# A change to a kernel

A Trainium2 kernel in raw Bass. Each change is traced through the code before it is run; then its result is given, and at the end why.

## The inputs

From the reference program:

~~~python
kernel_name = 'mk_xattn_seq_d2_seqx_r8_2ecdf2'
~~~

The reference program's inputs, by name, type and shape:

~~~text
x: float32 [64, 128, 128]
ctx_1024: float32 [64, 77, 128]
mask_Bx1xSxS2_ff0: float32 [64, 1, 128, 77]
mask_1x1xSxS2_ff0: float32 [1, 1, 128, 77]
mask_1xSxS2_bk1: bool [1, 128, 77]
L0_xattn_ln1_w: float32 [128]
L0_xattn_ln2_w: float32 [128]
L0_xattn_Wq: float32 [128, 1024]
L0_xattn_Wk: float32 [128, 256]
L0_xattn_Wv: float32 [128, 256]
L0_xattn_Wo: float32 [1024, 128]
L0_xattn_Wgate: float32 [128, 512]
L0_xattn_Wup: float32 [128, 512]
L0_xattn_Wdown: float32 [512, 128]
L1_xattn_position_encoding: float32 [1, 512, 128]
L1_xattn_content_bias: float32 [16, 64]
L1_xattn_position_bias: float32 [16, 64]
L1_xattn_segment_encoding: float32 [2, 16, 64]
L1_xattn_segment_bias: float32 [16, 64]
L1_xattn_Wq: float32 [128, 16, 64]
L1_xattn_Wk: float32 [128, 16, 64]
L1_xattn_Wv: float32 [128, 16, 64]
L1_xattn_Wr: float32 [128, 16, 64]
L1_xattn_Wo: float32 [128, 16, 64]
L1_xattn_ln1_gamma: float32 [128]
L1_xattn_ln1_beta: float32 [128]
L1_xattn_W1: float32 [128, 512]
L1_xattn_b1: float32 [512]
L1_xattn_W2: float32 [512, 128]
L1_xattn_b2: float32 [128]
L1_xattn_ln2_gamma: float32 [128]
L1_xattn_ln2_beta: float32 [128]
~~~

## The kernel

This version passes the check below. Parts that the changes do not touch are left out, as marked.

~~~python
from contextlib import ExitStack
import concourse.bass as bass
from concourse import mybir
F32 = mybir.dt.float32
U8 = mybir.dt.uint8
ALU = mybir.AluOpType
ACT = mybir.ActivationFunctionType
AX = mybir.AxisListType
B, S, C, H = 64, 128, 77, 128
NH, D = 16, 64
CC = NH // 2
GKV = 4
FF = 512
FC = FF // 128
J = S + C - 1
CW1 = C + 1
VW = D + 1
# ... lines 18 to 23 left out
def at_least(eng, sem, value):
    if isinstance(value, int) and value <= 0:
        return
    eng.wait_ge(sem, value)
def upto_last(count):
    return min(count, B) if isinstance(count, int) else count
# ... lines 30 to 35 left out
def by_pairs(eng, first, end, step):
    with eng.Fori(first // 2, end // 2) as half:
        for k in range(2):
            step(2 * half + (first % 2 + k), (first + k) % 2)
# ... lines 40 to 43 left out
def layer0(nc, d, x1T, ident, ps, halfneg):
    with ExitStack() as ctx:
# ... lines 46 to 53 left out
        wd = sb("wd", [128, FC, H])
# ... lines 55 to 57 left out
        XC = [sb(f"XC{p}", [128, 2, H]) for p in range(2)]
        XT = [sb(f"XT{p}", [128, S]) for p in range(2)]
        CT = [sb(f"CT{p}", [128, C]) for p in range(2)]
# ... lines 61 to 65 left out
        rstd = [sb(f"rstd{p}", [128, 2]) for p in range(2)]
# ... lines 67 to 70 left out
        VA = [sb(f"VA{p}", [C, GKV, VW]) for p in range(2)]
        QA = sb("QA", [128, NH, D])
        QB = sb("QB", [128, NH, D])
        QT = sb("QT", [128, CC, S])
# ... lines 75 to 81 left out
        XP = sb("XP", [128, H])
# ... lines 83 to 90 left out
        HT = sb("HT", [128, FC, S])
# ... lines 92 to 99 left out
        q_parts, q_roped, k_parts, k_roped = sem("q_parts"), sem("q_roped"), sem("k_parts"), sem("k_roped")
        qt_ready, kt_ready, qt_out, kt_out = sem("qt_ready"), sem("kt_ready"), sem("qt_out"), sem("kt_out")
        s_ready, s_masked, s_max, s_centred, p_ready = (sem(n) for n in ("s_ready", "s_masked", "s_max", "s_centred", "p_ready"))
        pt_ready, pt_out, pt_out_v = sem("pt_ready"), sem("pt_out"), sem("pt_out_v")
        pv_ready, sum_inv, a_ready = sem("pv_ready"), sem("sum_inv"), sem("a_ready")
        at_ready, at_out, wo_ready, xp_ready = sem("at_ready"), sem("at_out"), sem("wo_ready"), sem("xp_ready")
        sq2_ready, mean2_ready, rstd2_ready, hn_ready = (sem(n) for n in ("sq2_ready", "mean2_ready", "rstd2_ready", "hn_ready"))
        hnt_ready, hnt_out, gate_ready, up_ready = (sem(n) for n in ("hnt_ready", "hnt_out", "gate_ready", "up_ready"))
        tanh_ready, silu_ready, ht_ready = sem("tanh_ready"), sem("silu_ready"), sem("ht_ready")
        down_ready, x1t_out = sem("down_ready"), sem("x1t_out")
# ... lines 110 to 112 left out
        def _(sp):
            def load(b, p):
# ... lines 115 to 120 left out
                sp.dma_start(XT[p][:, :], d["xT"][b, :, :]).then_inc(x_in[p], 16)
                sp.dma_start(CT[p][:, :], d["ctxT"][:, b, :]).then_inc(x_in[p], 16)
# ... lines 123 to 133 left out
            sp.dma_start(wd[:, :, :], d["wd"]).then_inc(w_in, 16)
# ... lines 135 to 140 left out
            by_pairs(sp, 2, B, both)
        @block.tensor
        def _(pe):
            def project(f, p):
                at_least(pe, x_in[p], 40 * (f - p) + 80)
                at_least(pe, s_masked, 2 * f)
                for k in range(2):
                    mm = nc.tensor.matmul(ps[:, k, :], XT[p][:, :], wq[:, k * 512:(k + 1) * 512], start=True, stop=True)
                mm.then_inc(q_ready, 1)
            def project_kv(f, p):
                at_least(pe, xp_ready, f - 1)
# ... lines 152 to 158 stand in the diff
                for g, bank in enumerate((3, 4, 5, 7)):
                    for n in range(4 * g, 4 * g + 4):
                        mm = nc.tensor.transpose(ps[0:C, bank, (n % 4) * S:(n % 4 + 1) * S], P[:, n, :], ident[:, :])
                    mm.then_inc(pt_ready, 1)
            def transpose_normed(e):
                pe.wait_ge(hn_ready, e + 1)
                nc.tensor.transpose(ps[:, 6, 0:S], HN[:, :], ident[:, :]).then_inc(hnt_ready, 1)
            def gate_up(e):
                pe.wait_ge(hnt_out, e + 1)
                for k in range(FC):
                    mm = nc.tensor.matmul(ps[:, 6, k * S:(k + 1) * S], wgu[:, k * 128:(k + 1) * 128], HNT[:, :],
                                          start=True, stop=True)
                mm.then_inc(gate_ready, 1)
                at_least(pe, pt_out_v, upto_last(e + 2))
                for k in range(FC):
                    mm = nc.tensor.matmul(ps[:, 7, k * S:(k + 1) * S], wgu[:, FF + k * 128:FF + (k + 1) * 128], HNT[:, :],
                                          start=True, stop=True)
                mm.then_inc(up_ready, 1)
            def weigh_values(m, p):
                pe.wait_ge(pt_out, 3 * (m + 1))
                pe.wait_ge(pt_out_v, m + 1)
                for k, (a, z) in enumerate(BANKS):
                    for n in range(a, z):
                        g = n // 4
# ... lines 183 to 210 stand in the diff
                                                  KT[64 * u:64 * u + 64, k, :], start=True, stop=True)
                    mm.then_inc(s_ready, 1)
            def transpose_attn(m):
                pe.wait_ge(a_ready, 3 * (m + 1))
                for k in range(2):
                    for c in range(4 * k, 4 * k + 4):
                        mm = nc.tensor.transpose(ps[:, 3 + k, (c % 4) * S:(c % 4 + 1) * S],
                                                 A[:, c * 128:(c + 1) * 128], ident[:, :])
# ... lines 219 to 227 stand in the diff
                    mm = nc.tensor.matmul(ps[:, 2, 0:H], AT[:, c, :], wo[:, c, :], start=(c == 0), stop=(c == CC - 1))
                mm.then_inc(wo_ready, 1)
            def step(t, p, front=True, mid=True, end=True):
# ... lines 231 to 252 stand in the diff
            pe.wait_ge(w_scaled, 3)
            step(-1, 1, mid=False, end=False)
            step(0, 0, end=False)
            step(1, 1)
            step(2, 0)
            by_pairs(pe, 3, B - 1, step)
# ... lines 259 to 261 left out
        def _(act):
            def kv_evict(f, p):
# ... lines 264 to 267 left out
                nc.scalar.activation(KS[:, :], ps[0:C, 2, 0:GKV * D], ACT.Copy, scale=rstd[p][0:C, 1:2])
                nc.scalar.activation(VA[p][:, :, 0:D], ps[0:C, 2, GKV * D:].rearrange("c (g d) -> c g d", g=GKV),
                                     ACT.Copy, scale=rstd[p][0:C, 1:2]).then_inc(kv_out, 1)
            def probs_evict(m):
                for g, bank in enumerate((3, 4, 5)):
# ... lines 273 to 275 left out
                    nc.scalar.copy(PT[:, 4 * g:4 * g + 4, :], ps[0:C, bank, :].rearrange("c (n q) -> c n q", n=4)).then_inc(pt_out, 1)
            def normed_evict(e):
                act.wait_ge(hnt_ready, e + 1)
                at_least(act, up_ready, e)
                nc.scalar.copy(HNT[:, :], ps[:, 6, 0:S]).then_inc(hnt_out, 1)
            def tanh(e):
# ... lines 282 to 294 stand in the diff
                    nc.scalar.activation(P[:, 8 * k:8 * k + 8, :], P[:, 8 * k:8 * k + 8, :], ACT.Exp).then_inc(p_ready, 1)
            def attn_evict(m):
                at_least(act, wo_ready, m)
                for k in range(2):
                    act.wait_ge(at_ready, 2 * m + k + 1)
# ... lines 300 to 320 stand in the diff
            step(-1, 1, mid=False, end=False)
            step(0, 0, end=False)
            step(1, 1)
            step(2, 0)
            by_pairs(act, 3, B - 1, step)
# ... lines 326 to 328 left out
        def _(dve):
            def mean_squares(f, p):
                at_least(dve, x_in[p], 40 * (f - p) + 80)
                at_least(dve, summed, f)
                nc.vector.tensor_tensor(sq[:, :, :], XC[p][:, :, :], XC[p][:, :, :], ALU.mult).then_inc(squared, 1)
                dve.wait_ge(squared, f + 1)
                nc.vector.tensor_reduce(ss[:, :], sq[:, :, :], AX.X, ALU.add).then_inc(summed, 1)
                dve.wait_ge(summed, f + 1)
                at_least(dve, rstd_ready, f)
                nc.vector.tensor_scalar(ms[:, :], ss[:, :], 1.0 / H, EPS0, ALU.mult, ALU.add).then_inc(mean_ready, 1)
            def scaled_rope(f, p):
                dve.wait_ge(rstd_ready, f + 1)
                at_least(dve, q_parts, f)
                nc.vector.tensor_scalar(rope_s[:, :], rope_q[:, :], rstd[p][:, 0:1], None, ALU.mult).then_inc(rope_s_ready, 1)
            def rope(f):
# ... lines 344 to 350 left out
                nc.vector.tensor_tensor(QB[:, :, D // 2:], q[:, :, 0:D // 2], bcast_mid(rope_s[:, D + D // 2:], NH),
                                        ALU.mult).then_inc(q_parts, 1)
            def probs_evict(m):
                dve.wait_ge(pt_ready, 4 * (m + 1))
                at_least(dve, pv_ready, m)
                nc.vector.tensor_copy(PT[:, 12:16, :], ps[0:C, 7, :].rearrange("c (n q) -> c n q", n=4)).then_inc(pt_out_v, 1)
            def silu(e):
                dve.wait_ge(tanh_ready, e + 1)
                at_least(dve, ht_ready, e)
                nc.vector.scalar_tensor_tensor(SG[:, :], TH[:, :], 1.0, ps[:, 6, :], ALU.add, ALU.mult).then_inc(silu_ready, 1)
                dve.wait_ge(silu_ready, e + 1)
                dve.wait_ge(up_ready, e + 1)
                at_least(dve, down_ready, e)
                nc.vector.tensor_tensor(HT[:, :, :].rearrange("p k q -> p (k q)"), SG[:, :], ps[:, 7, :], ALU.mult).then_inc(ht_ready, 1)
            def normalise(m):
                dve.wait_ge(pv_ready, m + 1)
                at_least(dve, a_ready, 3 * m)
                for k, (a, z) in enumerate(BANKS):
                    o = ps[:, 3 + k, 0:(z - a) * VW].rearrange("p (n d) -> p n d", d=VW)
                    nc.vector.reciprocal(RS[:, a:z].unsqueeze(2), o[:, :, D:VW]).then_inc(sum_inv, 1)
                at_least(dve, at_ready, 2 * m)
                for k, (a, z) in enumerate(BANKS):
                    o = ps[:, 3 + k, 0:(z - a) * VW].rearrange("p (n d) -> p n d", d=VW)
                    dve.wait_ge(sum_inv, 3 * m + k + 1)
                    nc.vector.tensor_tensor(A[:, a * D:z * D].rearrange("p (n d) -> p n d", d=D), o[:, :, 0:D],
                                            bcast_last(RS[:, a:z], D), ALU.mult).then_inc(a_ready, 1)
            def mask_max(f, p):
                at_least(dve, pt_ready, 4 * f)
                at_least(dve, s_centred, 2 * f)
                for k in range(2):
                    dve.wait_ge(s_ready, 2 * f + k + 1)
# ... lines 382 to 384 left out
                    nc.vector.tensor_tensor(P[:, 8 * k:8 * k + 8, :].rearrange("p (k n) c -> p k n c", k=2), sc, mk,
                                            ALU.add).then_inc(s_masked, 1)
                for k in range(2):
                    dve.wait_ge(s_masked, 2 * f + k + 1)
                    nc.vector.tensor_reduce(MX[:, 8 * k:8 * k + 8], P[:, 8 * k:8 * k + 8, :], AX.X, ALU.max).then_inc(s_max, 1)
            def residual_norm(m, p):
# ... lines 391 to 393 left out
                nc.vector.tensor_tensor(XP[:, :], ps[:, 2, 0:H], XR[p][:, :], ALU.add).then_inc(xp_ready, 1)
                dve.wait_ge(xp_ready, m + 1)
                nc.vector.tensor_tensor(sq2[:, :], XP[:, :], XP[:, :], ALU.mult).then_inc(sq2_ready, 1)
                dve.wait_ge(sq2_ready, 2 * m + 1)
                nc.vector.tensor_reduce(ss2[:, :], sq2[:, :], AX.X, ALU.add).then_inc(sq2_ready, 1)
                dve.wait_ge(sq2_ready, 2 * m + 2)
                nc.vector.tensor_scalar(ms2[:, :], ss2[:, :], 1.0 / H, EPS0, ALU.mult, ALU.add).then_inc(mean2_ready, 1)
# ... lines 401 to 403 left out
            def step(t, p, front=True, mid=True, end=True, more=True):
                if front:
                    rope(t + 1)
                if mid:
                    probs_evict(t)
                if end:
                    silu(t - 1)
                if mid:
                    normalise(t)
                if front:
                    mask_max(t + 1, 1 - p)
                    if more:
                        mean_squares(t + 2, p)
                if mid:
                    residual_norm(t, p)
                if front and more:
                    scaled_rope(t + 2, p)
            for p in range(2):
                last = nc.vector.memset(XC[p][:, :, :], 0.0)
            last.then_inc(pads, 1)
            for p in range(2):
                last = nc.vector.memset(VA[p][:, :, :], 1.0)
# ... lines 426 to 475 left out
            def step(t, p, front=True, mid=True, more=True):
                if front:
                    rope_keys(t + 1)
                    rope_sum(t + 1)
                    centre(t + 1)
                    if more:
                        rstd_x(t + 2, p)
                if mid:
                    rstd_mlp(t)
# ... lines 485 to 494 left out
def prepare1(nc, d, t, ident, ones, ps):
    MT, GM, WT, U, DW, DC, ctxT = t["MT"], t["GM"], t["WT"], t["U"], t["DW"], t["DC"], t["ctxT"]
# ... lines 497 to 633 left out
def position_terms(nc, t, bd, x1T, ps):
    GM, WT, U = t["GM"], t["WT"], t["U"]
    with ExitStack() as ctx:
# ... lines 637 to 643 left out
        stored = [sem(f"stored{p}") for p in range(2)]
# ... lines 645 to 650 left out
        def _(act):
            def step(k, p):
                at_least(act, g_ready, 3 * (k - 1))
                nc.scalar.copy(xq[p][:, :, :], x1T[:, :, bass.ds(2 * k, 2)].rearrange("p b s -> p s b")).then_inc(xq_ready, 1)
            loop(act, step)
        @block.tensor
        def _(pe):
            def step(k, p):
                pe.wait_ge(xq_ready, k + 1)
                at_least(pe, w_added, 3 * (k - 1))
                for g, (a, z) in enumerate(BANKS):
                    nc.tensor.matmul(ps[:, 3 * p + g, 0:(z - a) * CW1], xq[p][:, :, :].rearrange("p s b -> p (s b)"),
                                     GM[:, a:z, bass.ds(S - 2 - 2 * k, CW1)], start=True, stop=True).then_inc(g_ready, 1)
            loop(pe, step)
        @block.vector
        def _(dve):
            def step(k, p):
                at_least(dve, stored[p], 16 * (k - p))
                for g, (a, z) in enumerate(BANKS):
                    dve.wait_ge(g_ready, 3 * k + g + 1)
                    nc.vector.tensor_tensor(ev[p][:, a:z, :], ps[:, 3 * p + g, 0:(z - a) * CW1].rearrange("p (n c) -> p n c", c=CW1),
                                            WT[:, a:z, bass.ds(S - 2 - 2 * k, CW1)], ALU.add).then_inc(w_added, 1)
            loop(dve, step)
        @block.gpsimd
        def _(pool):
            def step(k, p):
                pool.wait_ge(w_added, 3 * k + 3)
                nc.gpsimd.tensor_tensor(ev[p][:, :, :], ev[p][:, :, :], U[:, :, :], ALU.add).then_inc(u_added, 1)
            loop(pool, step)
        @block.sync
        def _(sp):
            def step(k, p):
                dma_after(sp, u_added, k + 1)
                for s in range(2):
                    sp.dma_start(bd[:, 2 * k + s, :], ev[p][64 * s:64 * s + 64, :, :].rearrange("b n c -> b (n c)")).then_inc(stored[p], 16)
            loop(sp, step)
            for p in range(2):
                sp.wait_ge(stored[p], 32 * (S // 4))
def layer1(nc, d, t, bd, out, x1T, ident, ps, halfneg):
    MT, DW, DC, ctxT = t["MT"], t["DW"], t["DC"], t["ctxT"]
    with ExitStack() as ctx:
# ... lines 692 to 695 left out
        wv = sb("wv", [128, NH * D])
# ... lines 697 to 700 left out
        rows = sb("rows", [128, 5, H])
# ... lines 702 to 704 left out
        XT = [sb(f"XT{p}", [128, S]) for p in range(2)]
        CT = [sb(f"CT{p}", [128, C]) for p in range(2)]
        BD = [sb(f"BD{p}", [128, NH, CW1]) for p in range(2)]
        DS = sb("DS", [128, NH])
        T = sb("T", [128, NH, C])
        Z = sb("Z", [128, NH, 2, C])
        X1 = [sb(f"X1{p}", [128, H]) for p in range(2)]
        VA = [sb(f"VA{p}", [C, NH, VW]) for p in range(2)]
        P = sb("P", [128, NH, C])
        MX = sb("MX", [128, NH])
        PT = sb("PT", [C, NH, S])
        RS = sb("RS", [128, NH])
        A = sb("A", [128, NH * D])
        AT = sb("AT", [128, CC, S])
        Y = sb("Y", [128, 2, H])
        st = sb("st", [128, 2, 6])
        mv = sb("mv", [128, 2, 2])
        ve = sb("ve", [128, 2])
        rs = sb("rs", [128, 2])
        NRM = sb("NRM", [128, 2, H])
        Z1 = sb("Z1", [128, H])
        ZB = sb("ZB", [128, H])
        ZT = sb("ZT", [128, S])
        HT = sb("HT", [128, FC, S])
        OUT = [sb(f"OUT{p}", [128, H]) for p in range(2)]
        w_in, pads = sem("w_in"), sem("pads")
        bd_in = [sem(f"bd_in{p}") for p in range(2)]
# ... lines 732 to 739 stand in the diff
        @block.sync
        def _(sp):
            def load(b, p):
# ... lines 743 to 749 left out
            for tile, n in ((wv, "wv1"), (w1, "w1"), (b1, "b1"), (seg8, "seg"), (nm, "cmask")):
# ... lines 751 to 753 left out
            sp.dma_start(rows[:, :, :], d["rows"].partition_broadcast(128)).then_inc(w_in, 16)
            def step(b, p):
                load(b, p)
                store(b - 2, p)
            def store(b, p):
                dma_after(sp, e["out_ready"], b + 1)
                sp.dma_start(out[b, :, :], OUT[p][:, :]).then_inc(stored[p], 16)
            by_pairs(sp, 2, B, step)
            store(B - 2, 0)
            store(B - 1, 1)
            for p in range(2):
# ... lines 765 to 775 stand in the diff
                for k in range(3):
                    if part == 1:
                        pe.wait_ge(e["z_out"], 3 * f + k + 1)
# ... lines 779 to 782 left out
                                              ctxT[:, bass.ds(f, 2), :].rearrange("p b c -> p (b c)"), start=True, stop=True)
                    mm.then_inc(e["z_ready"], 1)
            def transpose_probs(m):
# ... lines 786 to 792 stand in the diff
                        mm = nc.tensor.transpose(ps[0:C, bank, (n % 4) * S:(n % 4 + 1) * S], P[:, n, :], ident[:, :])
                    mm.then_inc(e["pt_ready"], 1)
            def transpose_normed(b):
                pe.wait_ge(e["z1_ready"], b + 1)
                nc.tensor.transpose(ps[:, 6, 0:S], Z1[:, :], ident[:, :]).then_inc(e["zt_ready"], 1)
            def up(b):
                pe.wait_ge(e["zt_out"], b + 1)
                for k in range(FC):
                    mm = nc.tensor.matmul(ps[:, 6, k * S:(k + 1) * S], w1[:, k * 128:(k + 1) * 128], ZT[:, :], start=True, stop=True)
                mm.then_inc(e["h_ready"], 1)
            def weigh_values(m, p):
                pe.wait_ge(e["pt_out"], 3 * (m + 1))
                pe.wait_ge(e["pt_out_v"], m + 1)
                for k, (a, z) in enumerate(BANKS):
                    for n in range(a, z):
                        mm = nc.tensor.matmul(ps[:, 3 + k, (n - a) * VW:(n - a + 1) * VW], PT[:, n, :], VA[p][:, n, :],
# ... lines 809 to 821 stand in the diff
                    pe.wait_ge(e["z_out"], 3 * f + 6)
                else:
                    pe.wait_ge(e["s_added"], 3 * f)
                for k, (a, z) in enumerate(BANKS):
                    nc.tensor.matmul(ps[:, k, 0:(z - a) * C], XT[p][:, :], Z[:, a:z, p, :],
                                     start=True, stop=True).then_inc(e["s_ready"], 1)
            def transpose_attn(m):
                pe.wait_ge(e["a_ready"], 3 * (m + 1))
                for k in range(2):
                    for c in range(4 * k, 4 * k + 4):
                        mm = nc.tensor.transpose(ps[:, 3 + k, (c % 4) * S:(c % 4 + 1) * S], A[:, c * 128:(c + 1) * 128], ident[:, :])
                    mm.then_inc(e["at_ready"], 1)
            def down(b):
                pe.wait_ge(e["ht_out"], b + 1)
                for k in range(FC):
                    mm = nc.tensor.matmul(ps[:, 5, 0:H], HT[:, k, :], w2[:, k, :], start=(k == 0), stop=(k == FC - 1))
# ... lines 838 to 850 stand in the diff
                    transpose_probs(t)
                if front and p == 1:
                    fold_context(t + 1, 1)
                if end:
                    transpose_normed(t - 1)
                    up(t - 1)
# ... lines 857 to 864 stand in the diff
                    down(t - 1)
# ... lines 866 to 882 stand in the diff
                if part == 0:
                    at_least(act, e["s_ready"], 3 * f)
                for k in range(3 * part, 3 * part + 3):
                    a, z = Z_HEADS[k]
                    act.wait_ge(e["z_ready"], 3 * f + k + 1)
                    nc.scalar.copy(Z[:, a:z, :, :].rearrange("p n b c -> p (n b c)"), ps[:, k % 3, 0:(z - a) * 2 * C]) \
                        .then_inc(e["z_out"], 1)
            def probs_evict(m):
                for g, bank in enumerate((3, 4, 5)):
# ... lines 892 to 894 left out
                    nc.scalar.copy(PT[:, 4 * g:4 * g + 4, :], ps[0:C, bank, :].rearrange("c (n q) -> c n q", n=4)).then_inc(e["pt_out"], 1)
            def normed_evict(b):
                act.wait_ge(e["zt_ready"], b + 1)
                at_least(act, e["h_ready"], b)
                nc.scalar.copy(ZT[:, :], ps[:, 6, 0:S]).then_inc(e["zt_out"], 1)
            def relu(b):
                act.wait_ge(e["h_ready"], b + 1)
                at_least(act, e["down_ready"], b)
                for k in range(FC):
                    last = nc.scalar.activation(HT[:, k, :], ps[:, 6, k * S:(k + 1) * S], ACT.Relu, bias=b1[:, k:k + 1])
                last.then_inc(e["ht_out"], 1)
            def values_evict(f, p):
# ... lines 907 to 913 stand in the diff
                    nc.scalar.activation(P[:, a:z, :], P[:, a:z, :], ACT.Exp).then_inc(e["p_ready"], 1)
            def attn_evict(m):
                at_least(act, e["wo_ready"], m)
                for k in range(2):
# ... lines 918 to 925 stand in the diff
                    fold_evict(t + 1, 1)
# ... lines 927 to 939 stand in the diff
            fetch(0, 0)
            step(-1, 1, mid=False, end=False)
            step(0, 0, end=False)
            step(1, 1)
            step(2, 0)
            by_pairs(act, 3, B - 3, step)
            step(B - 3, 1)
            step(B - 2, 0, more=False)
            step(B - 1, 1, front=False)
# ... lines 949 to 960 stand in the diff
                nc.vector.tensor_copy(PT[:, 12:16, :], ps[0:C, 7, :].rearrange("c (n q) -> c n q", n=4)).then_inc(e["pt_out_v"], 1)
            def normalise(m):
                dve.wait_ge(e["pv_ready"], m + 1)
                at_least(dve, e["a_ready"], 3 * m)
                for k, (a, z) in enumerate(BANKS):
                    o = ps[:, 3 + k, 0:(z - a) * VW].rearrange("p (n d) -> p n d", d=VW)
                    nc.vector.reciprocal(RS[:, a:z].unsqueeze(2), o[:, :, D:VW]).then_inc(e["sum_inv"], 1)
                at_least(dve, e["at_ready"], 2 * m)
                for k, (a, z) in enumerate(BANKS):
                    o = ps[:, 3 + k, 0:(z - a) * VW].rearrange("p (n d) -> p n d", d=VW)
                    dve.wait_ge(e["sum_inv"], 3 * m + k + 1)
                    nc.vector.tensor_tensor(A[:, a * D:z * D].rearrange("p (n d) -> p n d", d=D), o[:, :, 0:D],
                                            bcast_last(RS[:, a:z], D), ALU.mult).then_inc(e["a_ready"], 1)
            def add_max(f):
# ... lines 975 to 977 left out
                for k, (a, z) in enumerate(BANKS):
                    dve.wait_ge(e["s_ready"], 3 * f + k + 1)
                    nc.vector.tensor_tensor(P[:, a:z, :], ps[:, k, 0:(z - a) * C].rearrange("p (n c) -> p n c", c=C),
                                            T[:, a:z, :], ALU.add).then_inc(e["s_added"], 1)
                for k, (a, z) in enumerate(BANKS):
                    dve.wait_ge(e["s_added"], 3 * f + k + 1)
                    nc.vector.tensor_reduce(MX[:, a:z], P[:, a:z, :], AX.X, ALU.max).then_inc(e["s_max"], 1)
# ... lines 985 to 991 stand in the diff
                nc.vector.bn_stats(st[:, k, :], Y[:, k, :]).then_inc(stat, 1)
                dve.wait_ge(stat, 2 * b + 1)
                dve.nop(nofuse=True)
# ... lines 995 to 1037 stand in the diff
        def _(pool):
            def terms(f, p):
                pool.wait_ge(e["ds_ready"], f + 1)
                at_least(pool, e["s_added"], 3 * f)
                nc.gpsimd.tensor_tensor(T[:, :, :], bcast_mid(seg[:, :], NH), bcast_last(DS[:, :], C), ALU.mult).then_inc(e["t_seg"], 1)
                pool.wait_ge(e["t_seg"], f + 1)
                nc.gpsimd.tensor_tensor(T[:, :, :], T[:, :, :], bcast_mid(nm[:, :], NH), ALU.add).then_inc(e["t_mask"], 1)
# ... lines 1045 to 1085 stand in the diff
            return ctx.enter_context(nc.sbuf_tensor(name, shape, dt))
        ps = ctx.enter_context(nc.psum_tensor("ps", [128, 8, BANK], F32))
        bd = nc.dram_tensor("bd_scratch", [B, S, NH * CW1], F32, kind="Internal").ap()
        ident = sb("ident", [128, 128])
        ones = sb("ones", [128, 128])
        halfneg = sb("halfneg", [128, 2])
        x1T = sb("x1T", [128, B, S])
        c_in = ctx.enter_context(nc.semaphore("c_in"))
        with nc.Block() as block:
            @block.sync
            def _(sp):
                sp.dma_start(ident[:, :], d["ident"]).then_inc(c_in, 16)
# ... lines 1098 to 1104 left out
        with nc.sbuf_tensor("GM", [128, NH, J], F32) as GM, nc.sbuf_tensor("WT", [128, NH, J], F32) as WT, \
                nc.sbuf_tensor("U", [128, NH, CW1], F32) as U:
# ... lines 1107 to 1162 left out
~~~

## The check

Each version is built for the chip and then run in the instruction-level simulator with its race detector on. The run must end, and the outputs must be finite and agree with the reference within bounds. A version can fail by a data race, a semaphore race, a deadlock, NaN or inf, wrong values, a read of memory that it has not written, or a refusal by the build. The simulator fills memory that was never written with NaN and refuses most reads of bytes that still belong to an earlier tile.

## Change 1, to the kernel above

~~~diff
--- before.py
+++ after.py
@@ -152,7 +152,6 @@
                 nc.tensor.matmul(ps[0:C, 2, :], CT[p][:, :], wkv[:, :], start=True, stop=True).then_inc(kv_ready, 1)
             def transpose_probs(m):
                 at_least(pe, at_out, 2 * m)
-                at_least(pe, x1t_out, m - 1)
                 at_least(pe, a_ready, 3 * m)
                 at_least(pe, s_masked, 2 * (m + 1))
                 pe.wait_ge(p_ready, 2 * (m + 1))
@@ -183,28 +182,31 @@
                         mm = nc.tensor.matmul(ps[:, 3 + k, (n - a) * VW:(n - a + 1) * VW], PT[:, n, :], VA[p][:, g, :],
                                               start=True, stop=True)
                 mm.then_inc(pv_ready, 1)
-            def transpose_qk(f):
-                at_least(pe, silu_ready, f - 1)
-                at_least(pe, ht_ready, f - 1)
-                if isinstance(f, int) and f < 2:
-                    at_least(pe, pt_out_v, f)
-                    at_least(pe, xp_ready, f - 1)
-                pe.wait_ge(q_roped, f + 1)
-                for k in range(2):
-                    for c in range(4 * k, 4 * k + 4):
-                        mm = nc.tensor.transpose(ps[:, 6 + k, (c % 4) * S:(c % 4 + 1) * S],
-                                                 QA[:, 2 * c:2 * c + 2, :].rearrange("q u d -> q (u d)"), ident[:, :])
-                    mm.then_inc(qt_ready, 1)
+            def transpose_k(f):
                 pe.wait_ge(kv_out, f + 1)
                 pe.wait_ge(k_roped, f + 1)
                 for a in range(2):
                     mm = nc.tensor.transpose(ps[:, 2, a * C:(a + 1) * C], KA[:, a * 128:(a + 1) * 128], ident[0:C, 0:C])
                 mm.then_inc(kt_ready, 1)
+            def transpose_q(f, k):
+                if k == 0:
+                    at_least(pe, silu_ready, f - 1)
+                    if isinstance(f, int) and f < 2:
+                        at_least(pe, s_masked, 2 * f)
+                        at_least(pe, pt_out_v, f)
+                    pe.wait_ge(q_roped, f + 1)
+                else:
+                    at_least(pe, ht_ready, f - 1)
+                for c in range(4 * k, 4 * k + 4):
+                    mm = nc.tensor.transpose(ps[:, 6 + k, (c % 4) * S:(c % 4 + 1) * S],
+                                             QA[:, 2 * c:2 * c + 2, :].rearrange("q u d -> q (u d)"), ident[:, :])
+                mm.then_inc(qt_ready, 1)
             def scores(f):
-                pe.wait_ge(qt_out, 2 * (f + 1))
                 pe.wait_ge(kt_out, f + 1)
                 pe.wait_ge(q_parts, f + 1)
+                at_least(pe, x1t_out, f - 1)
                 for k in range(2):
+                    pe.wait_ge(qt_out, 2 * f + k + 1)
                     for i in range(4):
                         for u in range(2):
                             mm = nc.tensor.matmul(ps[:, S_BANKS[2 * k + u], i * C:(i + 1) * C], QT[64 * u:64 * u + 64, 4 * k + i, :],
@@ -219,9 +221,11 @@
                     mm.then_inc(at_ready, 1)
             def down(e):
                 pe.wait_ge(ht_ready, e + 1)
+                at_least(pe, q_parts, upto_last(e + 3))
+                at_least(pe, s_masked, 2 * upto_last(e + 2))
                 for k in range(FC):
-                    nc.tensor.matmul(ps[:, 5, 0:S], wd[:, k, :], HT[:, k, :], start=(k == 0), stop=False)
-                nc.tensor.matmul(ps[:, 5, 0:S], XP[:, :], ident[:, :], start=False, stop=True).then_inc(down_ready, 1)
+                    nc.tensor.matmul(ps[:, 0, 0:S], wd[:, k, :], HT[:, k, :], start=(k == 0), stop=False)
+                nc.tensor.matmul(ps[:, 0, 0:S], XP[:, :], ident[:, :], start=False, stop=True).then_inc(down_ready, 1)
             def project_out(m):
                 pe.wait_ge(at_out, 2 * (m + 1))
                 for c in range(CC):
@@ -231,22 +235,24 @@
                 if front:
                     project(t + 1, 1 - p)
                     project_kv(t + 1, 1 - p)
+                if end:
+                    transpose_normed(t - 1)
                 if mid:
                     transpose_probs(t)
                 if end:
-                    transpose_normed(t - 1)
                     gate_up(t - 1)
                 if mid:
                     weigh_values(t, p)
                 if front:
-                    transpose_qk(t + 1)
+                    transpose_k(t + 1)
+                    transpose_q(t + 1, 0)
+                if end:
+                    down(t - 1)
+                if front:
+                    transpose_q(t + 1, 1)
                     scores(t + 1)
                 if mid:
                     transpose_attn(t)
-                if end:
-                    if mid:
-                        pe.wait_ge(a_ready, 3 * (t + 1))
-                    down(t - 1)
                 if mid:
                     project_out(t)
             pe.wait_ge(w_in, 16 * NW)
@@ -282,13 +288,13 @@
                 act.wait_ge(gate_ready, e + 1)
                 at_least(act, silu_ready, e)
                 nc.scalar.activation(TH[:, :], ps[:, 6, :], ACT.Tanh, scale=0.5).then_inc(tanh_ready, 1)
-            def qk_evict(f):
+            def k_evict(f):
                 at_least(act, s_ready, 2 * f)
-                for k in range(2):
-                    act.wait_ge(qt_ready, 2 * f + k + 1)
-                    nc.scalar.copy(QT[:, 4 * k:4 * k + 4, :], ps[:, 6 + k, :].rearrange("c (n q) -> c n q", n=4)).then_inc(qt_out, 1)
                 act.wait_ge(kt_ready, f + 1)
                 nc.scalar.copy(KT[:, :, :], ps[:, 2, 0:2 * C].rearrange("p (a c) -> p a c", a=2)).then_inc(kt_out, 1)
+            def q_evict(f, k):
+                act.wait_ge(qt_ready, 2 * f + k + 1)
+                nc.scalar.copy(QT[:, 4 * k:4 * k + 4, :], ps[:, 6 + k, :].rearrange("c (n q) -> c n q", n=4)).then_inc(qt_out, 1)
             def exps(f):
                 for k in range(2):
                     act.wait_ge(s_centred, 2 * f + k + 1)
@@ -300,21 +306,25 @@
                     nc.scalar.copy(AT[:, 4 * k:4 * k + 4, :], ps[:, 3 + k, :].rearrange("c (n q) -> c n q", n=4)).then_inc(at_out, 1)
             def x1_evict(e):
                 act.wait_ge(down_ready, e + 1)
-                nc.scalar.copy(x1T[:, e, :], ps[:, 5, 0:S]).then_inc(x1t_out, 1)
+                nc.scalar.copy(x1T[:, e, :], ps[:, 0, 0:S]).then_inc(x1t_out, 1)
             def step(t, p, front=True, mid=True, end=True):
                 if front:
                     kv_evict(t + 1, 1 - p)
+                if end:
+                    normed_evict(t - 1)
                 if mid:
                     probs_evict(t)
                 if end:
-                    normed_evict(t - 1)
                     tanh(t - 1)
                 if front:
-                    qk_evict(t + 1)
-                if mid:
-                    attn_evict(t)
+                    k_evict(t + 1)
+                    q_evict(t + 1, 0)
                 if end:
                     x1_evict(t - 1)
+                if front:
+                    q_evict(t + 1, 1)
+                if mid:
+                    attn_evict(t)
                 if front:
                     exps(t + 1)
             act.wait_ge(pads, 2)
@@ -732,8 +742,8 @@
         stored = [sem(f"stored{p}") for p in range(2)]
         names = ("seg_ready xt_ready dd_ready ds_ready t_seg t_mask t_ready z_ready z_out v_ready v_out s_ready s_added s_max "
                  "s_centred p_ready pt_ready pt_out pt_out_v pv_ready sum_inv a_ready at_ready at_out wo_ready "
-                 "y_ready stat1 var1 rstd1 nrm1 gam1 z1_ready zb_ready zt_ready zt_out h_ready ht_out down_ready "
-                 "w_ready stat2 var2 rstd2 nrm2 gam2 out_ready").split()
+                 "y_ready stat1 var1 rstd1 nrm1 z1_ready zb_ready zt_ready zt_out h_ready ht_out down_ready "
+                 "w_ready stat2 var2 rstd2 nrm2 out_ready").split()
         e = {n: sem(n) for n in names}
         NW = 8
         block = ctx.enter_context(nc.Block())
@@ -765,11 +775,15 @@
                 sp.wait_ge(stored[p], 16 * (B // 2))
         @block.tensor
         def _(pe):
-            def front1(f, p):
-                pe.wait_ge(e["xt_ready"], f + 1)
-                at_least(pe, e["v_out"], 2 * f)
-                nc.tensor.matmul(ps[:, 7, 0:NH], XT[p][:, :], DW[:, :], start=True, stop=True)
-                nc.tensor.transpose(ps[:, 7, 128:256], XT[p][:, :], ident[:, :]).then_inc(e["dd_ready"], 1)
+            def rows_and_segments(f, p, rows_of=True, more=True):
+                if rows_of:
+                    at_least(pe, e["pt_out_v"], f)
+                    at_least(pe, e["v_out"], 2 * f + 2)
+                    mm = nc.tensor.transpose(ps[:, 7, 128:256], XT[p][:, :], ident[:, :])
+                if more:
+                    pe.wait_ge(e["xt_ready"], f + 2)
+                    mm = nc.tensor.matmul(ps[:, 7, 0:NH], XT[1 - p][:, :], DW[:, :], start=True, stop=True)
+                mm.then_inc(e["dd_ready"], 1)
             def fold_context(f, part):
                 if part == 0:
                     at_least(pe, e["s_added"], 3 * f)
@@ -786,7 +800,7 @@
                 at_least(pe, e["at_out"], 2 * m)
                 at_least(pe, e["a_ready"], 3 * m)
                 at_least(pe, e["w_ready"], m - 1)
-                pe.wait_ge(e["ds_ready"], upto_last(m + 2))
+                pe.wait_ge(e["v_out"], 2 * upto_last(m + 2))
                 pe.wait_ge(e["p_ready"], 3 * (m + 1))
                 for g, bank in enumerate((3, 4, 5, 7)):
                     for n in range(4 * g, 4 * g + 4):
@@ -809,13 +823,11 @@
                                               start=True, stop=True)
                 mm.then_inc(e["pv_ready"], 1)
             def values(f, p):
-                at_least(pe, e["ht_out"], f - 1)
-                at_least(pe, e["pt_out_v"], f)
-                if isinstance(f, int):
-                    pe.wait_ge(e["ds_ready"], f + 1)
-                    at_least(pe, e["y_ready"], f - 1)
-                for k in range(2):
-                    nc.tensor.matmul(ps[0:C, 6 + k, :], CT[p][:, :], wv[:, k * 512:(k + 1) * 512], start=True, stop=True) \
+                at_least(pe, e["w_ready"], f - 2)
+                at_least(pe, e["a_ready"], 3 * (f - 1))
+                pe.wait_ge(e["ds_ready"], f + 1)
+                for k, bank in enumerate((5, 7)):
+                    nc.tensor.matmul(ps[0:C, bank, :], CT[p][:, :], wv[:, k * 512:(k + 1) * 512], start=True, stop=True) \
                         .then_inc(e["v_ready"], 1)
             def scores(f, p):
                 if p == 0:
@@ -838,13 +850,12 @@
                 mm.then_inc(e["down_ready"], 1)
             def project_out(m, p):
                 pe.wait_ge(e["at_out"], 2 * (m + 1))
-                pe.wait_ge(e["v_out"], 2 * upto_last(m + 2))
                 for c in range(CC):
                     mm = nc.tensor.matmul(ps[:, 6, 0:H], AT[:, c, :], wo[:, c, :], start=(c == 0), stop=(c == CC - 1))
                 mm.then_inc(e["wo_ready"], 1)
-            def step(t, p, front=True, mid=True, end=True):
-                if front:
-                    front1(t + 1, 1 - p)
+            def step(t, p, front=True, mid=True, end=True, more=True):
+                if front:
+                    values(t + 1, 1 - p)
                     if p == 1:
                         fold_context(t + 1, 0)
                 if mid:
@@ -857,8 +868,8 @@
                 if mid:
                     weigh_values(t, p)
                 if front:
-                    values(t + 1, 1 - p)
                     scores(t + 1, 1 - p)
+                    rows_and_segments(t + 1, 1 - p, more=more)
                 if mid:
                     transpose_attn(t)
                 if end:
@@ -866,17 +877,21 @@
                 if mid:
                     project_out(t, p)
             pe.wait_ge(w_in, 16 * NW)
+            rows_and_segments(-1, 1, rows_of=False)
             step(-1, 1, mid=False, end=False)
             step(0, 0, end=False)
             step(1, 1)
             step(2, 0)
-            by_pairs(pe, 3, B - 1, step)
+            by_pairs(pe, 3, B - 3, step)
+            step(B - 3, 1)
+            step(B - 2, 0, more=False)
             step(B - 1, 1, front=False)
             step(B, 0, front=False, mid=False)
         @block.scalar
         def _(act):
             def fetch(f, p):
-                at_least(act, e["s_ready"], 3 * (f - 1))
+                if not isinstance(f, int) or f >= 2:
+                    act.wait_ge(e["dd_ready"], f)
                 nc.scalar.copy(XT[p][:, :], x1T[:, f, :])
                 nc.scalar.copy(CT[p][:, :], ctxT[:, f, :]).then_inc(e["xt_ready"], 1)
             def fold_evict(f, part):
@@ -907,7 +922,7 @@
                 at_least(act, e["pv_ready"], f - 1)
                 for k in range(2):
                     act.wait_ge(e["v_ready"], 2 * f + k + 1)
-                    nc.scalar.copy(VA[p][:, 8 * k:8 * k + 8, 0:D], ps[0:C, 6 + k, :].rearrange("c (n d) -> c n d", d=D)).then_inc(e["v_out"], 1)
+                    nc.scalar.copy(VA[p][:, 8 * k:8 * k + 8, 0:D], ps[0:C, 5 + 2 * k, :].rearrange("c (n d) -> c n d", d=D)).then_inc(e["v_out"], 1)
             def exps(f):
                 for k, (a, z) in enumerate(BANKS):
                     act.wait_ge(e["s_centred"], 3 * f + k + 1)
@@ -918,8 +933,12 @@
                     act.wait_ge(e["at_ready"], 2 * m + k + 1)
                     nc.scalar.copy(AT[:, 4 * k:4 * k + 4, :], ps[:, 3 + k, :].rearrange("c (n q) -> c n q", n=4)).then_inc(e["at_out"], 1)
             def step(t, p, front=True, mid=True, end=True, more=True):
-                if front and p == 1:
-                    fold_evict(t + 1, 0)
+                if front and more:
+                    fetch(t + 2, p)
+                if front:
+                    values_evict(t + 1, 1 - p)
+                    if p == 1:
+                        fold_evict(t + 1, 0)
                 if mid:
                     probs_evict(t)
                 if front and p == 1:
@@ -927,13 +946,9 @@
                 if end:
                     normed_evict(t - 1)
                     relu(t - 1)
-                if front:
-                    values_evict(t + 1, 1 - p)
                 if mid:
                     attn_evict(t)
                 if front:
-                    if more:
-                        fetch(t + 2, p)
                     exps(t + 1)
             act.wait_ge(pads, 1)
             act.wait_ge(w_in, 16 * NW)
@@ -949,12 +964,15 @@
             step(B, 0, front=False, mid=False)
         @block.vector
         def _(dve):
-            def segment_diff(f, p):
-                dve.wait_ge(e["dd_ready"], f + 1)
-                at_least(dve, e["t_seg"], f)
-                nc.vector.tensor_tensor(DS[:, :], ps[:, 7, 0:NH], DC[:, :], ALU.add)
-                at_least(dve, e["y_ready"], f - 1)
-                nc.vector.tensor_copy(X1[p][:, :], ps[:, 7, 128:256]).then_inc(e["ds_ready"], 1)
+            def rows_and_segments(f, p, rows_of=True, more=True):
+                dve.wait_ge(e["dd_ready"], f + 2)
+                if more:
+                    at_least(dve, e["t_seg"], f + 1)
+                    last = nc.vector.tensor_tensor(DS[:, :], ps[:, 7, 0:NH], DC[:, :], ALU.add)
+                if rows_of:
+                    at_least(dve, e["y_ready"], f - 1)
+                    last = nc.vector.tensor_copy(X1[p][:, :], ps[:, 7, 128:256])
+                last.then_inc(e["ds_ready"], 1)
             def probs_evict(m):
                 dve.wait_ge(e["pt_ready"], 4 * (m + 1))
                 at_least(dve, e["pv_ready"], m)
@@ -985,7 +1003,7 @@
                     dve.wait_ge(e["s_max"], 3 * f + k + 1)
                     nc.vector.tensor_tensor(P[:, a:z, :], P[:, a:z, :], bcast_last(MX[:, a:z], C), ALU.subtract) \
                         .then_inc(e["s_centred"], 1)
-            def layer_norm(k, b, source_ready):
+            def layer_norm(k, b, source_ready, outp, done, scale_row, shift_row):
                 stat, var, rstd, nrm = (e[n + str(k + 1)] for n in ("stat", "var", "rstd", "nrm"))
                 dve.wait_ge(source_ready, b + 1)
                 at_least(dve, stat, 2 * b)
@@ -995,43 +1013,49 @@
                 nc.vector.bn_aggr(mv[:, k, :], st[:, k, :]).then_inc(stat, 1)
                 dve.wait_ge(stat, 2 * b + 2)
                 nc.vector.tensor_scalar(ve[:, k:k + 1], mv[:, k, 1:2], EPS1, None, ALU.add).then_inc(var, 1)
+                nc.vector.scalar_tensor_tensor(NRM[:, k, :], Y[:, k, :], mv[:, k, 0:1], rows[:, scale_row, :],
+                                               ALU.subtract, ALU.mult).then_inc(nrm, 1)
+                dve.wait_ge(nrm, b + 1)
                 dve.wait_ge(rstd, b + 1)
-                at_least(dve, e["gam" + str(k + 1)], b)
-                nc.vector.tensor_scalar(NRM[:, k, :], Y[:, k, :], mv[:, k, 0:1], rs[:, k:k + 1], ALU.subtract, ALU.mult).then_inc(nrm, 1)
+                nc.vector.scalar_tensor_tensor(outp, NRM[:, k, :], rs[:, k:k + 1], rows[:, shift_row, :],
+                                               ALU.mult, ALU.add).then_inc(done, 1)
             def norm1(m, p):
                 dve.wait_ge(e["wo_ready"], m + 1)
-                at_least(dve, e["nrm1"], m)
                 nc.vector.tensor_tensor(Y[:, 0, :], ps[:, 6, 0:H], X1[p][:, :], ALU.add).then_inc(e["y_ready"], 1)
-                layer_norm(0, m, e["y_ready"])
-            def norm2(b):
+                at_least(dve, e["zt_ready"], m)
+                at_least(dve, e["zb_ready"], m)
+                layer_norm(0, m, e["y_ready"], Z1[:, :], e["z1_ready"], 0, 1)
+            def norm2(b, p):
                 dve.wait_ge(e["down_ready"], b + 1)
                 dve.wait_ge(e["zb_ready"], b + 1)
-                at_least(dve, e["nrm2"], b)
                 nc.vector.tensor_tensor(Y[:, 1, :], ps[:, 5, 0:H], ZB[:, :], ALU.add).then_inc(e["w_ready"], 1)
-                layer_norm(1, b, e["w_ready"])
-            def step(t, p, front=True, mid=True, end=True):
-                if front:
-                    segment_diff(t + 1, 1 - p)
+                at_least(dve, stored[p], 8 * (b - p))
+                layer_norm(1, b, e["w_ready"], OUT[p][:, :], e["out_ready"], 3, 4)
+            def step(t, p, front=True, mid=True, end=True, more=True):
                 if mid:
                     probs_evict(t)
                     normalise(t)
                 if front:
                     add_max(t + 1)
+                    rows_and_segments(t + 1, 1 - p, more=more)
+                if mid:
+                    norm1(t, p)
                 if end:
-                    norm2(t - 1)
-                if mid:
-                    norm1(t, p)
+                    norm2(t - 1, 1 - p)
             for p in range(2):
                 last = nc.vector.memset(VA[p][:, :, :], 1.0)
             last.then_inc(pads, 1)
             dve.wait_ge(w_in, 16 * NW)
             nc.vector.tensor_copy(seg[:, :], seg8[:, :])
             nc.vector.tensor_scalar(nm[:, :], nm[:, :], -1e30, None, ALU.mult).then_inc(e["seg_ready"], 1)
+            rows_and_segments(-1, 1, rows_of=False)
             step(-1, 1, mid=False, end=False)
             step(0, 0, end=False)
             step(1, 1)
             step(2, 0)
-            by_pairs(dve, 3, B - 1, step)
+            by_pairs(dve, 3, B - 3, step)
+            step(B - 3, 1)
+            step(B - 2, 0, more=False)
             step(B - 1, 1, front=False)
             step(B, 0, front=False, mid=False)
         @block.gpsimd
@@ -1045,41 +1069,32 @@
                 pool.wait_ge(e["t_mask"], f + 1)
                 at_least(pool, bd_in[p], 16 * (f - p) + 32)
                 nc.gpsimd.tensor_tensor(T[:, :, :], T[:, :, :], BD[p][:, :, 0:C], ALU.add).then_inc(e["t_ready"], 1)
-            def weigh_norm(k, b, scale_row, shift_row, outp, done):
-                var, rstd, nrm, gam = (e[n + str(k + 1)] for n in ("var", "rstd", "nrm", "gam"))
-                pool.wait_ge(var, b + 1)
-                at_least(pool, nrm, b)
-                nc.gpsimd.tensor_tensor(rs[:, k:k + 1], ve[:, k:k + 1], halfneg[:, 0:1], ALU.pow).then_inc(rstd, 1)
-                pool.wait_ge(nrm, b + 1)
-                nc.gpsimd.tensor_tensor(NRM[:, k, :], NRM[:, k, :], rows[:, scale_row, :], ALU.mult).then_inc(gam, 1)
-                pool.wait_ge(gam, b + 1)
-                nc.gpsimd.tensor_tensor(outp, NRM[:, k, :], rows[:, shift_row, :], ALU.add).then_inc(done, 1)
+            def rstd(k, b):
+                pool.wait_ge(e[f"var{k + 1}"], b + 1)
+                nc.gpsimd.tensor_tensor(rs[:, k:k + 1], ve[:, k:k + 1], halfneg[:, 0:1], ALU.pow).then_inc(e[f"rstd{k + 1}"], 1)
             def norm1(m):
-                at_least(pool, e["zt_ready"], m)
-                at_least(pool, e["zb_ready"], m)
-                weigh_norm(0, m, 0, 1, Z1[:, :], e["z1_ready"])
+                rstd(0, m)
                 pool.wait_ge(e["z1_ready"], m + 1)
-                at_least(pool, e["w_ready"], m)
                 nc.gpsimd.tensor_tensor(ZB[:, :], Z1[:, :], rows[:, 2, :], ALU.add).then_inc(e["zb_ready"], 1)
-            def norm2(b, p):
-                at_least(pool, stored[p], 8 * (b - p))
-                weigh_norm(1, b, 3, 4, OUT[p][:, :], e["out_ready"])
-            def step(t, p, front=True, mid=True, end=True):
-                if front:
-                    terms(t + 1, 1 - p)
+            def step(t, p, mid=True, end=True, more=True):
+                if mid:
+                    norm1(t)
                 if end:
-                    norm2(t - 1, 1 - p)
-                if mid:
-                    norm1(t)
+                    rstd(1, t - 1)
+                if more:
+                    terms(t + 2, p)
             pool.wait_ge(w_in, 16 * NW)
             pool.wait_ge(e["seg_ready"], 1)
+            terms(0, 0)
             step(-1, 1, mid=False, end=False)
             step(0, 0, end=False)
             step(1, 1)
             step(2, 0)
-            by_pairs(pool, 3, B - 1, step)
-            step(B - 1, 1, front=False)
-            step(B, 0, front=False, mid=False)
+            by_pairs(pool, 3, B - 3, step)
+            step(B - 3, 1)
+            step(B - 2, 0, more=False)
+            step(B - 1, 1, more=False)
+            step(B, 0, mid=False, more=False)
 def build(nc, d, out):
     with ExitStack() as ctx:
         def sb(name, shape, dt=F32):
~~~

### Trace

1. Hunks in order.
- L0 `transpose_probs`: drops `x1t_out, m - 1`; banks 3, 4, 5, 7.
- L0 `transpose_qk` splits into `transpose_k` (bank 2) and `transpose_q(f, k)` (banks 6, 7). `scores` gains `x1t_out, f - 1` and waits for `qt_out` per half.
- L0 `down`: output moves from bank 5 to bank 0, with waits on `q_parts` and `s_masked`.
- L0 PE and ACT steps: `transpose_normed`/`normed_evict` earlier, `down`/`x1_evict` between the two q halves, `a_ready` wait gone.
- L1 names: `gam1`, `gam2` gone.
- L1 PE: `front1` becomes `rows_and_segments` (bank 7, `dd_ready`); `values` moves to banks 5 and 7 at the head of the step; `project_out` loses `v_out`.
- L1 ACT: `fetch` waits on `dd_ready`; `values_evict` earlier, bank `5 + 2 * k`.
- L1 DVE: `segment_diff` replaced; `layer_norm` does the scale and shift itself; `norm1` now precedes `norm2`.
- L1 Pool: `weigh_norm` gone, `rstd` left; waits on `w_ready` and `stored` removed; `terms` runs one step ahead.

2. L0 bank 0. Does `down(t-1)` overwrite live q or scores? It waits `q_parts` e+3 = t+2, so `rope(t+1)` has finished, and `s_masked` 2(t+1), so scores of t are drained. At e = 62 and 63 `upto_last` caps both counts at 64 and 128. The next writer of bank 0 is `scores(t+1)`, which waits `x1t_out` ≥ t, the count after `x1_evict(t-1)`. `project(t+2)` waits `s_masked` 2(t+2), which follows those scores. At step 64, `down(63)` needs `ht_ready` 64, which needs `tanh(63)`, behind `x1_evict(62)` on the strict FIFO of ACT. `S_BANKS` is left out, so which banks each half takes cannot be confirmed; nothing printed contradicts the split.

3. L0 bank 6. `transpose_normed(t-1)` now runs before the `s_masked` wait of `transpose_probs(t)`. Can scores of t still be unread? `hn_ready` t follows `residual_norm(t-1)`, which DVE issues after `mask_max(t)` and after `silu(t-2)`. That closes it. `transpose_q(t+1, 0)` waits `silu_ready` t, and half 1 waits `ht_ready` t for bank 7.

4. L0 progress. PE runs k, q0, down, q1, scores; ACT runs `k_evict`, `q_evict 0`, `x1_evict`, `q_evict 1`. `down(t-1)` needs `silu(t-1)` and `rope(t+1)`, both before `mask_max(t+1)` on DVE. No cycle. The removed `a_ready` wait belonged to bank 5, which `down` no longer touches.

5. L1 counts. `rows_and_segments(-1)` gives `dd_ready` and `ds_ready` 1; `rows_and_segments(f)` gives f+2. `values(f)` waits `ds_ready` f+1, so the reads of the f-1 rows in bank 7 are over. For bank 5 it waits `w_ready` f-2 = t-1, matching `norm2(t-2)`, and `a_ready` 3t. `transpose_probs(t)` waits `v_out` 2(t+2), the eviction of `values(t+1)`. CT of f exists since `rows_and_segments(f-1)` waited `xt_ready` f+1. `fetch(t+2)` waits `dd_ready` t+2, the last read of XT of t; at t = 0 that is 2, given by the call in step -1.

6. L1 bank 7 at the tail. `transpose_probs(63)` has no `values(64)` before it. Is the X1 copy of row 63 finished? It waits `w_ready` 62, raised by `norm2(61)` on DVE after `rows_and_segments(63)` in step 62. Closed.

7. L1 Pool and T. `terms(t+2)` waits `ds_ready` t+3 and `s_added` 3(t+2), the previous use of T. `terms(0)` waits `ds_ready` 1, which the lead call supplies. `add_max(t+1)` needs terms made in step t-1. `norm1(t)` on DVE needs `rstd1`, which Pool produces before `terms(t+2)`. No cycle. The new `scalar_tensor_tensor` operands are all SBUF, with [128, 1] scalars, legal for VectorE.

8. ZB. Writer, Pool `norm1(m)`: `rstd(0, m)`, then `pool.wait_ge(e["z1_ready"], m + 1)`, then `nc.gpsimd.tensor_tensor(ZB[:, :], Z1[:, :], ...)`. The line `at_least(pool, e["w_ready"], m)` is deleted. Reader, DVE `norm2(b)`: waits `down_ready` and `zb_ready` b+1, then adds `ps[:, 5, 0:H]` and `ZB`, raising `w_ready`. Is the read of ZB of m-1 ordered before the write of m by another path?

9. First trip, t = 1. DVE runs `norm1(1)` and then `norm2(0)`. `norm1(1)` ends by raising `z1_ready` to 2. Pool step 1 is waiting for exactly that and writes ZB of row 1. DVE meanwhile needs `down_ready` 1 and `zb_ready` 1 and reads ZB for row 0. `w_ready` 1 comes only from that read. Pool's earlier waits in step 1 are `var1` 2, also raised inside `norm1(1)`, ahead of `norm2(0)`. Nothing Pool has waited on lies after the read. With the former order, `norm2(t-1)` before `norm1(t)`, `z1_ready` alone would have implied the read; the swap removes that as well.

10. Middle trip, t = 30: `z1_ready` 31 frees Pool to write ZB of 30, while DVE `norm2(29)` accepts `zb_ready` ≥ 30 and reads the same 512 bytes per partition. `zb_ready` 31 also satisfies that wait, so row 30's value may be used for row 29. ZB is a single buffer (`ZB = sb("ZB", [128, H])`). Last trip, t = 63: the same between ZB of 63 and `norm2(62)`. The Trainium skill's architecture page says engines are independent and order only through semaphores, so the pair is unordered every time.

11. L1 bank 5 at the tail. In step 64 PE runs only `transpose_normed(63)`, `up(63)`, `down(63)`. `down` waits `ht_out` 64, reached through `z1_ready` 64, which `norm1(63)` raises before DVE reads bank 5 in `norm2(62)`. No `w_ready` 63 wait stands there. This is a second unordered pair, met much later. For middle rows `values` and `transpose_probs` wait on `w_ready`.

12. Other `norm` state. Z1 is protected by `zt_ready` m and `zb_ready` m before `layer_norm`. OUT waits `stored[p]` 8(b-p), now on DVE. NRM is written and read by DVE with `nrm` waited. `rs` is rewritten only after `var` of the next row, issued after the last read. These hold.

13. Weighing. Layer 0 and the bank moves trace clean. The ZB overwrite is unordered from row 1 of layer 1 on every schedule; the bank 5 pair comes only at the end. Wrong values could follow from the ZB overwrite, but the race detector is expected to report the unordered write and read first. Forecast: a data race on ZB between the Pool add and the DVE add in `norm2`.

Verdict before the run: it fails with a data race (chance of passing: 4 in 100).

### Result

The version failed with a data race.

~~~text
RaceCondition: Single-core race (core 0)
WRITE(l1_ZB) without proper synchronization with prior op READ(l1_ZB) which is DVE instruction #1947, but this WRITE is only synchronized with DVE instructions through #1946.
Prior Instruction I-4195 : DVE TensorTensor wait:S[l1_zb_ready]>=1 out=[dt.float32@l1_Y_set+128:[[256, 128], [1, 128]]] in=[dt.float32@ps_set+2560:[[4096, 128], [1, 128]], dt.float32@l1_ZB_set:[[128, 128], [1, 128]]] op=AluOpType.add  update:S[l1_w_ready]++1
Current Instruction I-4733 :  PL TensorTensor wait:S[l1_z1_ready]>=2 out=[dt.float32@l1_ZB_set:[[128, 128], [1, 128]]] in=[dt.float32@l1_Z1_set:[[128, 128], [1, 128]], dt.float32@l1_rows_set+256:[[640, 128], [1, 128]]] op=AluOpType.add  update:S[l1_zb_ready]++1
~~~

## Trying a fix

Steps 8 and 9 found this: DVE #1947, waiting `l1_zb_ready`>=1, reads ZB in `norm2(0)`; Pool's write waits only `l1_z1_ready`>=2 and is ordered through #1946. Pool needs `w_ready` m. Step 11's tail pair on bank 5 needs `w_ready` b in `down`.

~~~diff
--- before.py
+++ after.py
@@ -846,4 +846,5 @@
             def down(b):
                 pe.wait_ge(e["ht_out"], b + 1)
+                at_least(pe, e["w_ready"], b)
                 for k in range(FC):
                     mm = nc.tensor.matmul(ps[:, 5, 0:H], HT[:, k, :], w2[:, k, :], start=(k == 0), stop=(k == FC - 1))
@@ -1076,4 +1077,5 @@
                 rstd(0, m)
                 pool.wait_ge(e["z1_ready"], m + 1)
+                at_least(pool, e["w_ready"], m)
                 nc.gpsimd.tensor_tensor(ZB[:, :], Z1[:, :], rows[:, 2, :], ALU.add).then_inc(e["zb_ready"], 1)
             def step(t, p, mid=True, end=True, more=True):
~~~

`w_ready` m is raised by the DVE read of ZB for row m-1, so the Pool write follows it. That read precedes the `rstd2` wait, and Pool made `rstd1` earlier, so no cycle forms. In `down`, count b comes from `norm2(b-1)`, issued a step earlier; only `down(63)` gains an ordering. The remaining risk is a later fault in the reordered layer 1 that this race hid, or one in left-out lines. Chance of passing: 88 in 100.

The patched version passed the check.

The run confirms that with both waits the version passes in the simulator; it was not run on a chip. The Pool wait cures the fault. It gives up an overlap: each `ZB` write waits for the previous row's read. The `rstd(1, t - 1)` queued behind it is not held longer by the wait itself, since its own wait on `var2` already follows that read. Restoring `norm2` before `norm1` on DVE would also order the pair, but would undo that swap, and on Pool `rstd(1, t - 1)` would have to go ahead of `norm1(t)` too, or DVE and Pool would deadlock. The wait in `down` was not tested alone, so no run shows that it was needed.

## Why change 1 failed

The deciding rule is the Trainium skill's overview page: engines run in parallel and only semaphores order them. Before the change the Pool wait on `w_ready` protected `ZB`, and so did the DVE order, `norm2` before `norm1`.

The hazard is real on a chip. Whether bytes go wrong depends on timing: `down(0)` precedes `project_out(1)` on PE, so the read's waits are already met when `norm1(1)` ends, and it may often win. Not run.

The trace in hindsight. The forecast was right, and steps 8 and 9 decided it; both hold. Step 2 leaves `S_BANKS` open, and step 3 relies on the left-out producer of `hn_ready`; the patched version supports both only in the simulator. Step 11's second fault is sound by the code, but no run reported it. The patched version does not have it, since `at_least(pe, e["w_ready"], b)` in `down` waits for 63 there.

To carry over. When a change swaps two stages on one engine and drops a wait on another, check for each buffer that some wait ahead of its next write, direct or through a chain, can be met only after the last read of what it holds, and repeat the check in the tail steps where front stages and their waits are missing.
